# Rescheduling of weight start-up, LayerNorm statistics, transposes and the scan in a hand-synchronised eight-core LayerNorm, ternary-weight and recurrence kernel

A Trainium2 kernel in raw Bass for eight cores, reviewed for correctness before it was run.

## The reference

~~~python
import numpy as np
import jax
import jax.numpy as jnp
def _softmax(x, axis=-1):
    return jax.nn.softmax(x, axis=axis)
def _gelu(x):
    return jax.nn.gelu(x, approximate=True)
def _silu(x):
    return jax.nn.silu(x)
def _sigmoid(x):
    return jax.nn.sigmoid(x)
def _layernorm(x, axis=-1, eps=1e-5):
    m = jnp.mean(x, axis=axis, keepdims=True)
    v = jnp.var(x, axis=axis, keepdims=True)
    return (x - m) / jnp.sqrt(v + eps)
def _scatter_add(tgt, idx, src, axis=0):
    return tgt.at[idx].add(src)
def _segment_sum(src, seg, n):
    return jax.ops.segment_sum(src, seg, n)
kernel_name = 'mk_prb_d1_jaxref_2048_1448e3'
def setup_inputs(seed: int = 0):
    np.random.seed(seed)
    _w = jnp.asarray
    def _L0_attn_setup():
        import jax, jax.numpy as jnp
        import numpy as np
        B, T, D, S = (8, 4096, 2048, 64)
        key = jax.random.key(seed)
        ks = jax.random.split(key, 7)
        sd_in = 1.0 / np.sqrt(D)
        sd_s = 1.0 / np.sqrt(S)
        x = jax.random.normal(ks[0], (B, T, D), jnp.float32)
        Wa = jax.random.uniform(ks[1], (S, D), jnp.float32, -sd_in, sd_in)
        ba = jax.random.uniform(ks[2], (S,), jnp.float32, -sd_in, sd_in)
        Wb = jax.random.uniform(ks[3], (S, D), jnp.float32, -sd_in, sd_in)
        bb = jax.random.uniform(ks[4], (S,), jnp.float32, -sd_in, sd_in)
        Wout = jax.random.uniform(ks[5], (D, S), jnp.float32, -sd_s, sd_s)
        bout = jax.random.uniform(ks[6], (D,), jnp.float32, -sd_s, sd_s)
        return {'x': x, 'Wa': Wa, 'ba': ba, 'Wb': Wb, 'bb': bb, 'Wout': Wout, 'bout': bout}
    _L0_attn_in = _L0_attn_setup()
    def _L0_ffn_setup():
        import jax, jax.numpy as jnp
        import numpy as np
        B, S, D_IN, D_OUT = (4, 2048, 2048, 2048)
        EPS = 1e-10
        key = jax.random.key(seed)
        kx, kw, kb = jax.random.split(key, 3)
        x = jax.random.normal(kx, (B, S, D_IN), dtype=jnp.float32)
        weight = jax.random.normal(kw, (D_OUT, D_IN), dtype=jnp.float32) * 0.02
        bias = jax.random.normal(kb, (D_OUT,), dtype=jnp.float32) * 0.02
        return {'x': x, 'weight': weight, 'bias': bias}
    _L0_ffn_in = _L0_ffn_setup()
    _d = {
        "L0_attn_x": _L0_attn_in["x"],
        "L0_attn_Wa": _L0_attn_in["Wa"],
        "L0_attn_ba": _L0_attn_in["ba"],
        "L0_attn_Wb": _L0_attn_in["Wb"],
        "L0_attn_bb": _L0_attn_in["bb"],
        "L0_attn_Wout": _L0_attn_in["Wout"],
        "L0_attn_bout": _L0_attn_in["bout"],
        "L0_ffn_weight": _L0_ffn_in["weight"],
        "L0_ffn_bias": _L0_ffn_in["bias"],
    }
    _x0 = _d["L0_attn_x"]
    _d["L0_attn_x"] = jax.random.normal(jax.random.fold_in(jax.random.key(seed), 1), (8, 4096, 2048), dtype=_x0.dtype)
    del _x0
    return _d
def reference(L0_attn_x, L0_attn_Wa, L0_attn_ba, L0_attn_Wb, L0_attn_bb, L0_attn_Wout, L0_attn_bout, L0_ffn_weight, L0_ffn_bias):
    def _L0_attn_ref(x, Wa, ba, Wb, bb, Wout, bout):
        import jax, jax.numpy as jnp
        import numpy as np
        B, T, D, S = (8, 4096, 2048, 64)
        a = jnp.tanh(jnp.einsum('btd,sd->bts', x, Wa) + ba)
        b = jnp.tanh(jnp.einsum('btd,sd->bts', x, Wb) + bb)
        def step(h, ab):
            at, bt = ab
            h = at * h + bt
            return (h, h)
        h0 = jnp.zeros((x.shape[0], Wa.shape[0]), x.dtype)
        _, hs = jax.lax.scan(step, h0, (jnp.swapaxes(a, 0, 1), jnp.swapaxes(b, 0, 1)))
        hs = jnp.swapaxes(hs, 0, 1)
        return x + jnp.einsum('bts,ds->btd', hs, Wout) + bout
    def _L0_ffn_ref(x, weight, bias):
        import jax, jax.numpy as jnp
        import numpy as np
        B, S, D_IN, D_OUT = (4, 2048, 2048, 2048)
        EPS = 1e-10
        scale = jnp.mean(jnp.abs(weight))
        w_t = jnp.clip(jnp.round(weight / (scale + EPS)), -1.0, 1.0)
        w_ste = weight + jax.lax.stop_gradient(w_t * scale - weight)
        return jnp.einsum('bsi,oi->bso', x, w_ste) + bias
    x = L0_attn_x
    xn = _layernorm(x, axis=-1)
    x = x + _L0_attn_ref(xn, L0_attn_Wa, L0_attn_ba, L0_attn_Wb, L0_attn_bb, L0_attn_Wout, L0_attn_bout) + _L0_ffn_ref(xn, L0_ffn_weight, L0_ffn_bias)
    return x
~~~

## The kernel before

This version passed the check below.

~~~python
import numpy as np
from contextlib import ExitStack
import concourse.bass as bass
import concourse.mybir as mybir
from concourse.bass_utils import run_bass_kernel_spmd
F32 = mybir.dt.float32
BF16 = mybir.dt.bfloat16
F16 = mybir.dt.float16
I32 = mybir.dt.int32
I16 = mybir.dt.int16
AF = mybir.ActivationFunctionType
OP = mybir.AluOpType
AX = mybir.AxisListType
T, D, S = 4096, 2048, 64
TT = 128
NT = T // TT
NCH = D // 128
NQ = 4
QW = D // NQ
NBANK = 6
NP = NT // 2
HD = D // 2
HC = NCH // 2
NSX = 6
MAGIC = 0x5F3759DF
INV_WN = 1.0 / (D * D)
EPS_W = 1e-10
EPS_LN = 1e-5
ABS_ACT = [c for c in range(NCH - 1) if c % 2 == 0]
ABS_DVE = [c for c in range(NCH - 1) if c % 2 == 1]
N_AA = len(ABS_ACT) + 1
N_AD = len(ABS_DVE) + 1
RND_DVE = [0, 3, 6, 9, 12, 15]
RND_ACT = [c for c in range(NCH) if c not in RND_DVE]
PLAIN = [(t, q) for t in range(3) for q in range(NQ)] + [(3, 2), (3, 3), (3, 0), (3, 1)]
NPL = len(PLAIN)
SLOTS = [("X", "A11", "B11", None, 0, 0), ("Z", "A12", "B21", "ha0", 0, 0),
         ("X", "S2", "T2", None, 1, 0), ("Y", "S3", "T3", None, 1, 1),
         ("X", "S1", "T1", "hb1", 1, 1), ("Y", "A22", "T4", "hb0", 1, 0),
         ("X", "S4", "B22", "hd", 0, 1)]
NSL = 2 * len(SLOTS)
def unit_no(p, k):
    return NPL + NSL * (p - 2) + k + 1
def last_use(t):
    if t < 4:
        return 1 + max(i for i, (tt, _) in enumerate(PLAIN) if tt == t)
    return unit_no(t // 2, 3 if t % 2 == 0 else 11)
ORD = list(range(6)) + [t for n in range(3, NP) for t in (2 * n + 1, 2 * n)]
POS = {t: i for i, t in enumerate(ORD)}
TURNED = 6
def build():
    nc = bass.Bass("TRN2", target_bir_lowering=False)
    x_d = nc.dram_tensor("x", [T, D], F32, kind="ExternalInput").ap()
    wt_d = nc.dram_tensor("wt", [D, D], F32, kind="ExternalInput").ap()
    wab_d = nc.dram_tensor("wab", [128, NCH * 128], F32, kind="ExternalInput").ap()
    bab_d = nc.dram_tensor("bab", [128, 1], F32, kind="ExternalInput").ap()
    wo_d = nc.dram_tensor("wo", [S, D], F32, kind="ExternalInput").ap()
    bo_d = nc.dram_tensor("bo", [1, D], F32, kind="ExternalInput").ap()
    bi_d = nc.dram_tensor("bi", [1, D], F32, kind="ExternalInput").ap()
    idn_d = nc.dram_tensor("idn", [128, 128], F16, kind="ExternalInput").ap()
    y_d = nc.dram_tensor("y", [T, D], F32, kind="ExternalOutput").ap()
    with ExitStack() as est:
        e = est.enter_context
        def sb(name, shape, dt):
            return e(nc.sbuf_tensor(name, shape, dt))
        def sem(name):
            return e(nc.semaphore(name))
        wbuf = sb("wbuf", [128, NCH * D], F32)
        wab = sb("wab_s", [128, NCH * 128], BF16)
        wocv = sb("wocv", [65, D], BF16)
        sx = sb("sx", [128, NSX * D], F32)
        xnT = sb("xnT", [128, 4 * D], F16)
        hA = sb("hA", [65, 4 * TT], BF16)
        hD = sb("hD", [128, 2 * TT], BF16)
        sa = sb("sa", [64, 2 * TT], F32)
        sb0 = sb("sb0", [64, 2 * TT], F32)
        hs = sb("hs", [64, 2 * TT], F32)
        h_in = sb("h_in", [64, 1], F32)
        bab = sb("bab_s", [128, 1], F32)
        sidn = sb("sidn", [128, 128], F16)
        ones = sb("ones", [128, 128], F32)
        acc_a = sb("acc_a", [128, N_AA], F32)
        acc_d = sb("acc_d", [128, N_AD], F32)
        tot = sb("tot", [128, 1], F32)
        scl = sb("scl", [128, 1], F32)
        inv = sb("inv", [128, 1], F32)
        ninv = sb("ninv", [128, 1], F32)
        bst = sb("bst", [128, 2 * 24], F32)
        mv = sb("mv", [128, 4 * 2], F32)
        msq = sb("msq", [128, 1], F32)
        uu = sb("uu", [128, 1], F32)
        yr = sb("yr", [128, 4], F32)
        p1r = sb("p1r", [128, 4], F32)
        nmr = sb("nmr", [128, 4], F32)
        magic = sb("magic", [128, 1], I32)
        two_i = sb("two_i", [128, 1], I32)
        shi = sb("shi", [128, 1], I32)
        pu = e(nc.psum_tensor("pu", [128, NBANK * QW], F32))
        ptr = e(nc.psum_tensor("ptr", [128, 1024], F16))
        pab = e(nc.psum_tensor("pab", [128, 512], F32))
        s_x = [sem(f"s_x{i}") for i in range(NSX)]
        s_st = [sem(f"s_st{i}") for i in range(NSX)]
        s_w = [sem(f"s_w{c}") for c in range(NCH)]
        s_idn = sem("s_idn")
        s_bab = sem("s_bab")
        s_bo = sem("s_bo")
        s_bi = sem("s_bi")
        s_wabl = sem("s_wabl")
        s_wol = sem("s_wol")
        s_wo2 = sem("s_wo2")
        s_brow = sem("s_brow")
        s_ms = sem("s_ms")
        s_aa = sem("s_aa")
        s_ad = sem("s_ad")
        s_sum = sem("s_sum")
        s_inv = sem("s_inv")
        s_hrow = sem("s_hrow")
        s_rnd = sem("s_rnd")
        s_rnv = sem("s_rnv")
        s_tern = sem("s_tern")
        s_T = sem("s_T")
        s_S = sem("s_S")
        s_mv = sem("s_mv")
        s_stats = sem("s_stats")
        s_xnb = sem("s_xnb")
        s_tr = sem("s_tr")
        s_xnT = sem("s_xnT")
        s_dt = sem("s_dt")
        s_ab = sem("s_ab")
        s_tanh = sem("s_tanh")
        s_scan = sem("s_scan")
        s_hsb = sem("s_hsb")
        s_unit = sem("s_unit")
        s_ev = sem("s_ev")
        s_v = sem("s_v")
        block = e(nc.Block())
        def wslot(c):
            return wbuf[:, c * D:(c + 1) * D]
        wh = wbuf[:, :].bitcast(F16)
        def wpart(c, lo, hi):
            return wh[:, 2 * D * c + lo:2 * D * c + hi]
        def wpair(c, lo, hi):
            return wh[:, 2 * D * c:2 * D * (c + 2)].rearrange(
                "p (c w) -> p c w", c=2)[:, :, lo:hi]
        wint = xnT[:, 3 * D:4 * D].bitcast(I16)
        wo2 = wpart(5, HD, D).bitcast(BF16)
        xnb = wpair(6, HD, D)
        def xs(t, lo=0, hi=D):
            return sx[:, (t % NSX) * D + lo:(t % NSX) * D + hi]
        def xT(t, lo=0, hi=D):
            return xnT[:, (t % 4) * D + lo:(t % 4) * D + hi]
        def bank(b):
            return pu[:, b * QW:(b + 1) * QW]
        def sfac(n, i):
            c = {1: 0, 2: 1, 3: 2, 4: 3 + n % 2}[i]
            return wpart(c, HD, D)
        def left(p, name, c):
            if name == "A11":
                return xT(2 * p, 128 * c, 128 * (c + 1))
            if name == "A12":
                return xT(2 * p, HD + 128 * c, HD + 128 * (c + 1))
            if name == "A22":
                return xT(2 * p + 1, HD + 128 * c, HD + 128 * (c + 1))
            return sfac(p, int(name[1]))[:, 128 * c:128 * (c + 1)]
        def right(name, c, h):
            slot, lo = {"B11": (0, 0), "B21": (HC, 0), "B22": (HC, HD),
                        "T1": (0, D), "T2": (0, D + HD),
                        "T3": (HC, D), "T4": (HC, D + HD)}[name]
            return wpart(slot + c, lo + h * QW, lo + (h + 1) * QW)
        def slot_bank(p, k):
            x0, z0 = (0, 4) if p % 2 == 0 else (4, 0)
            return {"X": x0, "Y": 2, "Z": z0}[SLOTS[k // 2][0]] + k % 2
        def target(p, k):
            _, _, _, _, tile, half = SLOTS[k // 2]
            return 2 * p + tile, half * HD + (k % 2) * QW
        @block.sync
        def _(sync):
            def load(t):
                if t >= NSX:
                    sync.wait_ge(s_st[t % NSX], 32 * (t // NSX))
                sync.dma_start(out=xs(t), in_=x_d[TT * t:TT * (t + 1), :]
                               ).then_inc(s_x[t % NSX], 16)
            def store(t, lo, hi, evicted, inc=16):
                sync.wait_ge(s_ev, evicted)
                sync.dma_start(out=y_d[TT * t:TT * (t + 1), lo:hi], in_=xs(t, lo, hi)
                               ).then_inc(s_st[t % NSX], 16)
            def turn(t):
                sync.wait_ge(s_xnb, POS[t] + 1)
                sync.wait_ge(s_unit, last_use(t - 4))
                for half in range(2):
                    sync.dma_start_transpose(
                        out=xT(t, half * HD, (half + 1) * HD).rearrange(
                            "p (c w) -> p c w", c=HC),
                        in_=xnb[:, half, :]).then_inc(s_dt, 16)
            load(0)
            load(1)
            for c in range(NCH):
                sync.dma_start(out=wslot(c),
                               in_=wt_d[128 * c:128 * (c + 1), :]
                               ).then_inc(s_w[c], 16)
            load(2)
            load(3)
            sync.wait_ge(s_brow, 1)
            load(4)
            load(5)
            for t in range(4):
                store(t, 0, HD, last_use(t))
                store(t, HD, D, last_use(t))
                if t == 1:
                    load(7)
                    load(6)
            for p in range(2, NP):
                n = p + 1
                if n < NP:
                    turn(ORD[2 * n])
                if p + 2 < NP:
                    load(2 * p + 5)
                    load(2 * p + 4)
                if n < NP:
                    turn(ORD[2 * n + 1])
                a, b = 2 * p, 2 * p + 1
                store(a, 0, HD, unit_no(p, 3))
                store(b, HD, D, unit_no(p, 9))
                store(b, 0, HD, unit_no(p, 11))
                if p + 1 < NP:
                    store(a, HD, D, unit_no(p, 13))
                else:
                    store(a, HD, HD + QW, unit_no(p, 12))
                    store(a, HD + QW, D, unit_no(p, 13))
            for i in range(NSX):
                tiles = len(range(i, NT, NSX))
                more = 16 if i == (NT - 2) % NSX else 0
                sync.wait_ge(s_st[i], 32 * tiles + more)
        @block.scalar
        def _(scalar):
            scalar.dma_start(out=sidn[:, :], in_=idn_d[:, :]).then_inc(s_idn, 16)
            scalar.dma_start(out=bab[:, :], in_=bab_d[:, :]).then_inc(s_bab, 16)
            scalar.dma_start(out=xs(4)[64:65, :], in_=bo_d[:, :]).then_inc(s_bo, 16)
            scalar.dma_start(out=xs(5)[64:65, :], in_=bi_d[:, :]).then_inc(s_bi, 16)
            def norm(t):
                scalar.wait_ge(s_stats, POS[t] + 1)
                if t == 3:
                    scalar.wait_ge(s_tern, NCH)
                elif 4 <= t < TURNED:
                    scalar.wait_ge(s_unit, last_use(t - 4))
                i = t % 4
                if t < TURNED:
                    scalar.activation(xT(t), xs(t), AF.Identity, bias=nmr[:, i:i + 1],
                                      scale=yr[:, i:i + 1]).then_inc(s_xnb, 1)
                    return
                if POS[t] == TURNED:
                    scalar.wait_ge(s_T, 8)
                    scalar.wait_ge(s_unit, 14)
                else:
                    scalar.wait_ge(s_dt, 32 * (POS[t] - TURNED))
                two = xs(t).rearrange("p (h w) -> p h w", h=2)
                scalar.activation(xnb, two, AF.Identity, bias=nmr[:, i:i + 1],
                                  scale=yr[:, i:i + 1]).then_inc(s_xnb, 1)
            def resid(t):
                scalar.wait_ge(s_xnb, POS[t] + 1)
                i = t % 4
                scalar.activation(xs(t), xs(t), AF.Identity, bias=nmr[:, i:i + 1],
                                  scale=p1r[:, i:i + 1]).then_inc(s_v, 1)
            def evict_T(t, half):
                scalar.wait_ge(s_tr, 2 * POS[t] + half + 1)
                scalar.copy(xT(t, half * HD, (half + 1) * HD), ptr[:, :]
                            ).then_inc(s_xnT, 1)
            def gates(n):
                scalar.wait_ge(s_ab, n + 1)
                if n >= 1:
                    scalar.wait_ge(s_scan, n)
                scalar.activation(sa[:, :], pab[0:64, 0:2 * TT], AF.Tanh,
                                  bias=bab[0:64, :])
                scalar.activation(sb0[:, :], pab[64:128, 0:2 * TT], AF.Tanh,
                                  bias=bab[64:128, :]).then_inc(s_tanh, 1)
            def states(n):
                scalar.wait_ge(s_scan, n + 1)
                if n >= 2:
                    scalar.wait_ge(s_unit, 8 * (n - 1) if n < 4 else
                                   unit_no(n - 2, NSL - 1))
                i = n % 2
                if n >= 2:
                    scalar.activation(hD[0:64, i * TT:(i + 1) * TT], hs[:, 0:TT],
                                      AF.Identity, bias=0.0, scale=inv[0:64, :])
                    scalar.activation(hD[64:128, i * TT:(i + 1) * TT], hs[:, TT:2 * TT],
                                      AF.Identity, bias=0.0, scale=ninv[0:64, :])
                scalar.activation(hA[0:64, 2 * i * TT:2 * (i + 1) * TT], hs[:, :],
                                  AF.Identity, bias=0.0, scale=inv[0:64, :]
                                  ).then_inc(s_hsb, 1)
            def absum(c, i, lo, hi):
                scalar.wait_ge(s_w[c], 16)
                if i >= 1:
                    scalar.wait_ge(s_aa, i)
                scalar.activation(pu[:, 0:hi - lo],
                                  wbuf[:, c * D + lo:c * D + hi], AF.Abs,
                                  accum_out=acc_a[:, i:i + 1]).then_inc(s_aa, 1)
            absum(0, 0, 0, D)
            norm(0)
            norm(1)
            absum(2, 1, 0, D)
            evict_T(0, 0)
            evict_T(0, 1)
            evict_T(1, 0)
            evict_T(1, 1)
            for i, c in enumerate(ABS_ACT):
                if i >= 2:
                    absum(c, i, 0, D)
                if i == 3:
                    resid(0)
                    resid(1)
            absum(NCH - 1, N_AA - 1, 0, D // 2)
            scalar.wait_ge(s_inv, 1)
            scalar.wait_ge(s_bab, 16)
            for i, c in enumerate(RND_ACT):
                scalar.activation(wslot(c).bitcast(I16)[:, 0:D], wslot(c), AF.Identity,
                                  bias=0.0, scale=inv[:, :]).then_inc(s_rnd, 1)
                if i == 5:
                    gates(0)
                elif i == 8:
                    states(0)
            for n in range(1, NP):
                f, s = ORD[2 * n], ORD[2 * n + 1]
                norm(f)
                if n < TURNED // 2:
                    evict_T(f, 0)
                    norm(s)
                    evict_T(f, 1)
                    resid(f)
                    evict_T(s, 0)
                    evict_T(s, 1)
                else:
                    resid(f)
                    norm(s)
                resid(s)
                gates(n)
                states(n)
        @block.vector
        def _(vector):
            vector.memset(ones[:, :], 1.0)
            vector.memset(h_in[:, :], 0.0).then_inc(s_ms, 1)
            def stats(t):
                vector.wait_ge(s_x[t % NSX], 16 * (t // NSX + 1))
                lo = (t % 2) * 24
                for q in range(4):
                    vector.bn_stats(bst[:, lo + 6 * q:lo + 6 * q + 6],
                                    xs(t, 512 * q, 512 * (q + 1)))
                vector.drain()
                i = 2 * (t % 4)
                vector.bn_aggr(mv[:, i:i + 2], bst[:, lo:lo + 24]).then_inc(s_mv, 1)
            def scan(n):
                vector.wait_ge(s_tanh, n + 1)
                if n >= 1:
                    vector.wait_ge(s_hsb, n)
                vector.tensor_tensor_scan(hs[:, :], sa[:, :], sb0[:, :], h_in[:, 0:1],
                                          OP.mult, OP.add).then_inc(s_scan, 1)
                vector.drain()
                vector.tensor_copy(h_in[:, 0:1], hs[:, 2 * TT - 1:2 * TT])
            def add_to(out, b):
                vector.scalar_tensor_tensor(out, bank(b), scl[:, :], out,
                                            OP.mult, OP.add).then_inc(s_ev, 1)
            def plain(u):
                t, q = PLAIN[u]
                vector.wait_ge(s_v, POS[t] + 1)
                vector.wait_ge(s_unit, u + 1)
                add_to(xs(t, q * QW, (q + 1) * QW), u % NBANK)
            def take(p, k):
                t, lo = target(p, k)
                vector.wait_ge(s_v, POS[t] + 1)
                before = [j for j in range(k) if target(p, j) == (t, lo)]
                if before:
                    vector.wait_ge(s_ev, unit_no(p, before[-1]))
                vector.wait_ge(s_unit, unit_no(p, k))
                add_to(xs(t, lo, lo + QW), slot_bank(p, k))
            def absum(c, i, lo, hi):
                vector.wait_ge(s_w[c], 16)
                vector.tensor_reduce(acc_d[:, i:i + 1],
                                     wbuf[:, c * D + lo:c * D + hi], axis=AX.X,
                                     op=OP.add, apply_absolute_value=True
                                     ).then_inc(s_ad, 1)
            def ternary(c):
                of = wint if c in RND_DVE else wslot(c).bitcast(I16)[:, 0:D]
                if c in RND_DVE:
                    vector.wait_ge(s_rnv, RND_DVE.index(c) + 1)
                else:
                    vector.wait_ge(s_rnd, RND_ACT.index(c) + 1)
                vector.tensor_scalar(wpart(c, 0, D), of, -1.0, 1.0,
                                     OP.max, OP.min).then_inc(s_tern, 1)
            def rounded(c):
                if c > 0:
                    vector.wait_ge(s_tern, RND_DVE[RND_DVE.index(c) - 1] + 1)
                vector.tensor_scalar(wint, wslot(c), inv[:, :], None,
                                     OP.mult).then_inc(s_rnv, 1)
            def t1(c):
                vector.tensor_tensor(wpair(c, D, D + HD), wpair(c, HD, D),
                                     wpair(c, 0, HD), OP.subtract).then_inc(s_T, 1)
            def t3(c):
                vector.tensor_tensor(wpair(HC + c, D, D + HD), wpair(HC + c, HD, D),
                                     wpair(c, HD, D), OP.subtract).then_inc(s_T, 1)
            def t2(c):
                vector.tensor_tensor(wpair(c, D + HD, 2 * D), wpair(HC + c, D, D + HD),
                                     wpair(c, 0, HD), OP.add).then_inc(s_T, 1)
            def t4(c):
                vector.tensor_tensor(wpair(HC + c, D + HD, 2 * D), wpair(HC + c, 0, HD),
                                     wpair(c, D + HD, 2 * D), OP.subtract
                                     ).then_inc(s_T, 1)
            def s13(n):
                a, b = 2 * n, 2 * n + 1
                if n < TURNED // 2:
                    vector.wait_ge(s_xnT, 4 * n + 4)
                else:
                    vector.wait_ge(s_dt, 32 * (2 * n + 2 - TURNED))
                vector.tensor_tensor(sfac(n, 1), xT(b, 0, HD), xT(b, HD, D), OP.add
                                     ).then_inc(s_S, 1)
                vector.tensor_tensor(sfac(n, 3), xT(a, 0, HD), xT(b, 0, HD), OP.subtract
                                     ).then_inc(s_S, 1)
            def s2(n):
                vector.wait_ge(s_S, 4 * (n - 2) + 2)
                vector.tensor_tensor(sfac(n, 2), sfac(n, 1), xT(2 * n, 0, HD),
                                     OP.subtract).then_inc(s_S, 1)
            def s4(n):
                vector.wait_ge(s_S, 4 * (n - 2) + 3)
                vector.tensor_tensor(sfac(n, 4), xT(2 * n, HD, D), sfac(n, 2),
                                     OP.subtract).then_inc(s_S, 1)
            stats(0)
            stats(1)
            vector.wait_ge(s_bo, 16)
            vector.wait_ge(s_bi, 16)
            vector.tensor_tensor(wocv[64:65, :], xs(4)[64:65, :], xs(5)[64:65, :],
                                 OP.add).then_inc(s_brow, 1)
            for i, c in enumerate(ABS_DVE):
                absum(c, i, 0, D)
            absum(NCH - 1, N_AD - 1, D // 2, D)
            vector.wait_ge(s_sum, 1)
            vector.reduce_sum(tot[:, :], pab[:, 256:256 + N_AA + N_AD], axis=AX.X)
            vector.drain()
            vector.tensor_scalar(scl[:, :], tot[:, :], INV_WN, EPS_W, OP.mult, OP.add)
            vector.drain()
            vector.reciprocal(inv[:, :], scl[:, :]).then_inc(s_inv, 1)
            vector.drain()
            rounded(0)
            for c in range(NCH):
                ternary(c)
                if c == 3:
                    stats(2)
                elif c == 6:
                    stats(3)
                elif c == 10:
                    scan(0)
                elif c == 13:
                    vector.tensor_scalar(ninv[:, :], inv[:, :], -1.0, None, OP.mult
                                         ).then_inc(s_inv, 1)
                if c + 2 in RND_DVE:
                    rounded(c + 2)
            for u in range(6):
                plain(u)
            for c in range(0, HC, 2):
                t1(c)
            plain(6)
            plain(7)
            stats(4)
            scan(1)
            t3(0)
            t3(2)
            plain(8)
            plain(9)
            stats(5)
            t3(4)
            t3(6)
            plain(10)
            plain(11)
            vector.wait_ge(s_T, 8)
            for c in range(0, HC, 2):
                t2(c)
            plain(12)
            plain(13)
            stats(ORD[6])
            plain(14)
            plain(15)
            s13(2)
            s2(2)
            s4(2)
            scan(2)
            stats(ORD[7])
            for p in range(2, NP):
                n, m = p + 1, p + 2
                take(p, 0)
                take(p, 1)
                if p == 2:
                    vector.wait_ge(s_T, 12)
                    t4(0)
                    t4(2)
                take(p, 2)
                take(p, 3)
                if p == 2:
                    t4(4)
                    t4(6)
                take(p, 4)
                take(p, 5)
                if m < NP:
                    stats(ORD[2 * m])
                take(p, 6)
                take(p, 7)
                if m < NP:
                    stats(ORD[2 * m + 1])
                take(p, 8)
                take(p, 9)
                if n < NP:
                    s13(n)
                take(p, 10)
                if n < NP:
                    s2(n)
                take(p, 11)
                if n < NP:
                    s4(n)
                    scan(n)
                take(p, 12)
                take(p, 13)
        @block.tensor
        def _(tensor):
            used = {}
            def turn(t, half):
                if half == 0:
                    tensor.wait_ge(s_xnb, POS[t] + 1)
                if POS[t] > 0 or half > 0:
                    tensor.wait_ge(s_xnT, 2 * POS[t] + half)
                for c in range(8):
                    lo = half * HD + 128 * c
                    ins = tensor.transpose(ptr[:, 128 * c:128 * (c + 1)],
                                           xT(t, lo, lo + 128), sidn[:, :])
                ins.then_inc(s_tr, 1)
            def gate(n):
                if n < TURNED // 2:
                    tensor.wait_ge(s_xnT, 4 * n + 4)
                else:
                    tensor.wait_ge(s_dt, 32 * (2 * n + 2 - TURNED))
                if n >= 1:
                    tensor.wait_ge(s_tanh, n)
                two = xnT[:, (2 * n % 4) * D:(2 * n % 4 + 2) * D].rearrange(
                    "p (t w) -> p t w", t=2)
                for c in range(NCH):
                    ins = tensor.matmul(pab[:, 0:2 * TT], wab[:, 128 * c:128 * (c + 1)],
                                        two[:, :, 128 * c:128 * (c + 1)],
                                        start=(c == 0), stop=(c == NCH - 1))
                ins.then_inc(s_ab, 1)
            def plain_part(u, lo, hi):
                t, q = PLAIN[u]
                b = u % NBANK
                if lo == 0:
                    if b in used:
                        tensor.wait_ge(s_ev, used[b])
                    used[b] = u + 1
                for c in range(lo, hi):
                    tensor.matmul(bank(b), xT(t, 128 * c, 128 * (c + 1)),
                                  wpart(c, q * QW, (q + 1) * QW), start=(c == 0),
                                  stop=False)
            def plain_mix(u):
                t, q = PLAIN[u]
                tensor.wait_ge(s_hsb, t // 2 + 1)
                tensor.matmul(bank(u % NBANK), hA[:, (t % 4) * TT:(t % 4 + 1) * TT],
                              wocv[:, q * QW:(q + 1) * QW], start=False, stop=True
                              ).then_inc(s_unit, 1)
            def plain(u):
                plain_part(u, 0, NCH)
                plain_mix(u)
            def slot(p, k):
                _, lname, rname, state, _, _ = SLOTS[k // 2]
                b = slot_bank(p, k)
                h = k % 2
                tensor.wait_ge(s_ev, used[b])
                used[b] = unit_no(p, k)
                if p == 2 and rname[0] == "T":
                    tensor.wait_ge(s_T, {"1": 4, "3": 8, "2": 12, "4": 16}[rname[1]])
                if lname[0] == "S":
                    tensor.wait_ge(s_S, 4 * (p - 2) + {"1": 1, "3": 2, "2": 3, "4": 4
                                                       }[lname[1]])
                fresh = lname in ("A11", "A12", "S3")
                for c in range(HC):
                    ins = tensor.matmul(bank(b), left(p, lname, c), right(rname, c, h),
                                        start=(fresh and c == 0),
                                        stop=(state is None and c == HC - 1),
                                        skip_group_check=not fresh)
                i = p % 2
                if state is not None:
                    tensor.wait_ge(s_hsb, p + 1)
                if state == "ha0":
                    ins = tensor.matmul(bank(b), hA[:, 2 * i * TT:(2 * i + 1) * TT],
                                        wocv[:, h * QW:(h + 1) * QW],
                                        start=False, stop=True,
                                        skip_group_check=not fresh)
                elif state == "hb0":
                    ins = tensor.matmul(bank(b), hA[:, (2 * i + 1) * TT:2 * (i + 1) * TT],
                                        wocv[:, h * QW:(h + 1) * QW],
                                        start=False, stop=True,
                                        skip_group_check=not fresh)
                elif state == "hb1":
                    ins = tensor.matmul(bank(b), hA[:, (2 * i + 1) * TT:2 * (i + 1) * TT],
                                        wocv[:, HD + h * QW:HD + (h + 1) * QW],
                                        start=False, stop=True,
                                        skip_group_check=not fresh)
                elif state == "hd":
                    if p == 2:
                        tensor.wait_ge(s_wo2, 32)
                    ins = tensor.matmul(bank(b), hD[:, i * TT:(i + 1) * TT],
                                        wo2[:, h * QW:(h + 1) * QW],
                                        start=False, stop=True,
                                        skip_group_check=not fresh)
                ins.then_inc(s_unit, 1)
            tensor.wait_ge(s_idn, 16)
            turn(0, 0)
            turn(0, 1)
            turn(1, 0)
            turn(1, 1)
            def busy(n):
                for _ in range(n):
                    tensor.matmul(bank(5), xnT[:, 0:128], xnT[:, 0:QW], start=True,
                                  stop=True)
            tensor.wait_ge(s_ms, 1)
            tensor.wait_ge(s_xnT, 4)
            tensor.wait_ge(s_w[NCH - 2], 16)
            busy(8)
            tensor.wait_ge(s_aa, N_AA)
            tensor.matmul(pab[:, 256:256 + N_AA], ones[:, :], acc_a[:, :],
                          start=True, stop=True)
            tensor.wait_ge(s_ad, N_AD)
            tensor.matmul(pab[:, 256 + N_AA:256 + N_AA + N_AD], ones[:, :],
                          acc_d[:, :], start=True, stop=True).then_inc(s_sum, 1)
            busy(10)
            for c in range(NCH):
                tensor.wait_ge(s_tern, c + 1)
                for u in range(6):
                    plain_part(u, c, c + 1)
                if c == 3:
                    tensor.wait_ge(s_wabl, 16)
                    gate(0)
            tensor.wait_ge(s_brow, 1)
            tensor.wait_ge(s_hrow, 1)
            tensor.wait_ge(s_wol, 16)
            for u in range(6):
                plain_mix(u)
            turn(2, 0)
            plain(6)
            turn(2, 1)
            plain_part(7, 0, HC)
            turn(3, 0)
            plain_part(7, HC, NCH)
            plain_mix(7)
            turn(3, 1)
            plain_part(8, 0, NCH)
            gate(1)
            plain_part(9, 0, NCH)
            plain_mix(8)
            plain_mix(9)
            plain(10)
            plain(11)
            turn(4, 0)
            plain(12)
            turn(4, 1)
            plain(13)
            turn(5, 0)
            plain(14)
            turn(5, 1)
            plain(15)
            gate(2)
            for p in range(2, NP):
                n = p + 1
                for k in range(NSL):
                    slot(p, k)
                    if n < NP and k == 8:
                        gate(n)
        @block.gpsimd
        def _(g):
            g.memset(magic[:, :], MAGIC)
            g.memset(two_i[:, :], 2)
            def chain(t):
                i = t % 4
                m = mv[:, 2 * i:2 * i + 1]
                r = yr[:, i:i + 1]
                g.wait_ge(s_mv, POS[t] + 1)
                if t >= 4:
                    g.wait_ge(s_xnb, POS[t - 4] + 1)
                    g.wait_ge(s_v, POS[t - 4] + 1)
                g.drain()
                g.tensor_scalar(uu[:, :], mv[:, 2 * i + 1:2 * i + 2], EPS_LN, None,
                                OP.add)
                g.drain()
                g.tensor_tensor(shi[:, :], uu[:, :].bitcast(I32), two_i[:, :],
                                OP.divide)
                g.drain()
                g.tensor_tensor(r.bitcast(I32), magic[:, :], shi[:, :], OP.subtract)
                for _i in range(3):
                    g.drain()
                    g.tensor_tensor(msq[:, :], r, r, OP.mult)
                    g.drain()
                    g.tensor_tensor(msq[:, :], msq[:, :], uu[:, :], OP.mult)
                    g.drain()
                    g.tensor_scalar(msq[:, :], msq[:, :], -0.5, 1.5, OP.mult, OP.add)
                    g.drain()
                    g.tensor_tensor(r, r, msq[:, :], OP.mult)
                g.drain()
                g.tensor_tensor(nmr[:, i:i + 1], m, r, OP.mult)
                g.tensor_scalar(p1r[:, i:i + 1], r, 1.0, None, OP.add)
                g.drain()
                g.tensor_scalar(nmr[:, i:i + 1], nmr[:, i:i + 1], -1.0, None, OP.mult)
                g.drain().then_inc(s_stats, 1)
            chain(0)
            chain(1)
            g.wait_ge(s_w[NCH - 3], 16)
            g.dma_start(out=wab[:, :], in_=wab_d[:, :]).then_inc(s_wabl, 16)
            g.dma_start(out=wocv[0:64, :], in_=wo_d[:, :]).then_inc(s_wol, 16)
            g.wait_ge(s_inv, 1)
            for i in range(4):
                g.tensor_scalar(hA[64:65, i * TT:(i + 1) * TT], ones[64:65, :],
                                inv[64:65, :], None, OP.mult)
            g.drain().then_inc(s_hrow, 1)
            for t in ORD[2:6]:
                chain(t)
            g.wait_ge(s_unit, 14)
            g.wait_ge(s_T, 8)
            g.dma_start(out=wo2[0:64, :], in_=wo_d[:, HD:D]).then_inc(s_wo2, 16)
            g.dma_start(out=wo2[64:128, :], in_=wo_d[:, HD:D]).then_inc(s_wo2, 16)
            for t in ORD[6:]:
                chain(t)
    return nc
_CACHE = {}
def kernel(L0_attn_x, L0_attn_Wa, L0_attn_ba, L0_attn_Wb, L0_attn_bb,
           L0_attn_Wout, L0_attn_bout, L0_ffn_weight, L0_ffn_bias):
    f32 = np.float32
    x = np.ascontiguousarray(np.asarray(L0_attn_x, dtype=f32))
    wab = np.concatenate([np.asarray(L0_attn_Wa, dtype=f32),
                          np.asarray(L0_attn_Wb, dtype=f32)], axis=0)
    wab = np.ascontiguousarray(wab.reshape(128, NCH, 128).transpose(2, 1, 0)
                               ).reshape(128, NCH * 128)
    bab = np.concatenate([np.asarray(L0_attn_ba, dtype=f32),
                          np.asarray(L0_attn_bb, dtype=f32)]).reshape(128, 1)
    wo = np.ascontiguousarray(np.asarray(L0_attn_Wout, dtype=f32).T)
    bo = np.asarray(L0_attn_bout, dtype=f32).reshape(1, D)
    wt = np.ascontiguousarray(np.asarray(L0_ffn_weight, dtype=f32).T)
    bi = np.asarray(L0_ffn_bias, dtype=f32).reshape(1, D)
    if "nc" not in _CACHE:
        _CACHE["nc"] = build()
    nc = _CACHE["nc"]
    idn = np.eye(128, dtype=f32).astype(np.float16)
    shared = dict(wab=wab, bab=bab, wo=wo, bo=bo, bi=bi, wt=wt, idn=idn)
    in_maps = [dict(shared, x=np.ascontiguousarray(x[b])) for b in range(8)]
    res = run_bass_kernel_spmd(nc, in_maps, core_ids=list(range(8)))
    out = np.stack([np.asarray(res.results[b]["y"]) for b in range(8)], axis=0)
    return out.astype(np.float32, copy=False)
~~~

## The change

The change shortens the start-up and tightens the steady loop. The last weight chunk arrives as two DMAs so the absolute-value sum can begin on its first half. The two sets of partial sums share one tensor and one matmul, and chunk 0 is rounded and clipped in halves so the first matmuls start sooner. GpSimd computes inverse deviations for tile pairs 0-1, 2-3 and 4-5 in one chain each. In the loop the odd tile of the next pair is normalised and transposed ahead, while the gate matmul and the scan move earlier in each pair.

~~~diff
--- before.py
+++ after.py
@@ -27,10 +27,10 @@
 EPS_W = 1e-10
 EPS_LN = 1e-5
 ABS_ACT = [c for c in range(NCH - 1) if c % 2 == 0]
 ABS_DVE = [c for c in range(NCH - 1) if c % 2 == 1]
-N_AA = len(ABS_ACT) + 1
-N_AD = len(ABS_DVE) + 1
+N_AA = len(ABS_ACT) + 2
+N_AD = len(ABS_DVE) + 2
 RND_DVE = [0, 3, 6, 9, 12, 15]
 RND_ACT = [c for c in range(NCH) if c not in RND_DVE]
 PLAIN = [(t, q) for t in range(3) for q in range(NQ)] + [(3, 2), (3, 3), (3, 0), (3, 1)]
 NPL = len(PLAIN)
@@ -78,30 +78,30 @@
         h_in = sb("h_in", [64, 1], F32)
         bab = sb("bab_s", [128, 1], F32)
         sidn = sb("sidn", [128, 128], F16)
         ones = sb("ones", [128, 128], F32)
-        acc_a = sb("acc_a", [128, N_AA], F32)
-        acc_d = sb("acc_d", [128, N_AD], F32)
+        acc = sb("acc", [128, N_AA + N_AD], F32)
         tot = sb("tot", [128, 1], F32)
         scl = sb("scl", [128, 1], F32)
         inv = sb("inv", [128, 1], F32)
         ninv = sb("ninv", [128, 1], F32)
         bst = sb("bst", [128, 2 * 24], F32)
         mv = sb("mv", [128, 4 * 2], F32)
-        msq = sb("msq", [128, 1], F32)
-        uu = sb("uu", [128, 1], F32)
+        msq = sb("msq", [128, 2], F32)
+        uu = sb("uu", [128, 2], F32)
         yr = sb("yr", [128, 4], F32)
         p1r = sb("p1r", [128, 4], F32)
         nmr = sb("nmr", [128, 4], F32)
-        magic = sb("magic", [128, 1], I32)
-        two_i = sb("two_i", [128, 1], I32)
-        shi = sb("shi", [128, 1], I32)
+        magic = sb("magic", [128, 2], I32)
+        two_i = sb("two_i", [128, 2], I32)
+        shi = sb("shi", [128, 2], I32)
         pu = e(nc.psum_tensor("pu", [128, NBANK * QW], F32))
         ptr = e(nc.psum_tensor("ptr", [128, 1024], F16))
         pab = e(nc.psum_tensor("pab", [128, 512], F32))
         s_x = [sem(f"s_x{i}") for i in range(NSX)]
         s_st = [sem(f"s_st{i}") for i in range(NSX)]
         s_w = [sem(f"s_w{c}") for c in range(NCH)]
+        s_wl = sem("s_wl")
         s_idn = sem("s_idn")
         s_bab = sem("s_bab")
         s_bo = sem("s_bo")
         s_bi = sem("s_bi")
@@ -193,12 +193,17 @@
                             "p (c w) -> p c w", c=HC),
                         in_=xnb[:, half, :]).then_inc(s_dt, 16)
             load(0)
             load(1)
-            for c in range(NCH):
+            for c in range(NCH - 1):
                 sync.dma_start(out=wslot(c),
                                in_=wt_d[128 * c:128 * (c + 1), :]
                                ).then_inc(s_w[c], 16)
+            c = NCH - 1
+            sync.dma_start(out=wbuf[:, c * D:c * D + HD],
+                           in_=wt_d[128 * c:128 * (c + 1), 0:HD]).then_inc(s_w[c], 16)
+            sync.dma_start(out=wbuf[:, c * D + HD:(c + 1) * D],
+                           in_=wt_d[128 * c:128 * (c + 1), HD:D]).then_inc(s_wl, 16)
             load(2)
             load(3)
             sync.wait_ge(s_brow, 1)
             load(4)
@@ -208,20 +213,22 @@
                 store(t, HD, D, last_use(t))
                 if t == 1:
                     load(7)
                     load(6)
+            turn(7)
             for p in range(2, NP):
-                n = p + 1
+                n, m = p + 1, p + 2
+                a, b = 2 * p, 2 * p + 1
+                if m < NP:
+                    load(2 * m + 1)
                 if n < NP:
-                    turn(ORD[2 * n])
-                if p + 2 < NP:
-                    load(2 * p + 5)
-                    load(2 * p + 4)
-                if n < NP:
-                    turn(ORD[2 * n + 1])
-                a, b = 2 * p, 2 * p + 1
+                    turn(2 * n)
+                if m < NP:
+                    load(2 * m)
                 store(a, 0, HD, unit_no(p, 3))
                 store(b, HD, D, unit_no(p, 9))
+                if m < NP:
+                    turn(2 * m + 1)
                 store(b, 0, HD, unit_no(p, 11))
                 if p + 1 < NP:
                     store(a, HD, D, unit_no(p, 13))
                 else:
@@ -237,11 +244,11 @@
             scalar.dma_start(out=bab[:, :], in_=bab_d[:, :]).then_inc(s_bab, 16)
             scalar.dma_start(out=xs(4)[64:65, :], in_=bo_d[:, :]).then_inc(s_bo, 16)
             scalar.dma_start(out=xs(5)[64:65, :], in_=bi_d[:, :]).then_inc(s_bi, 16)
             def norm(t):
-                scalar.wait_ge(s_stats, POS[t] + 1)
+                scalar.wait_ge(s_stats, POS[t] + 1 if t >= TURNED else t // 2 * 2 + 2)
                 if t == 3:
-                    scalar.wait_ge(s_tern, NCH)
+                    scalar.wait_ge(s_tern, NCH + 1)
                 elif 4 <= t < TURNED:
                     scalar.wait_ge(s_unit, last_use(t - 4))
                 i = t % 4
                 if t < TURNED:
@@ -288,13 +295,15 @@
                                   AF.Identity, bias=0.0, scale=inv[0:64, :]
                                   ).then_inc(s_hsb, 1)
             def absum(c, i, lo, hi):
                 scalar.wait_ge(s_w[c], 16)
+                if hi > HD and lo > 0:
+                    scalar.wait_ge(s_wl, 16)
                 if i >= 1:
                     scalar.wait_ge(s_aa, i)
                 scalar.activation(pu[:, 0:hi - lo],
                                   wbuf[:, c * D + lo:c * D + hi], AF.Abs,
-                                  accum_out=acc_a[:, i:i + 1]).then_inc(s_aa, 1)
+                                  accum_out=acc[:, i:i + 1]).then_inc(s_aa, 1)
             absum(0, 0, 0, D)
             norm(0)
             norm(1)
             absum(2, 1, 0, D)
@@ -307,34 +316,37 @@
                     absum(c, i, 0, D)
                 if i == 3:
                     resid(0)
                     resid(1)
-            absum(NCH - 1, N_AA - 1, 0, D // 2)
+            absum(NCH - 1, N_AA - 2, 0, QW)
+            absum(NCH - 1, N_AA - 1, HD, HD + QW)
             scalar.wait_ge(s_inv, 1)
             scalar.wait_ge(s_bab, 16)
             for i, c in enumerate(RND_ACT):
                 scalar.activation(wslot(c).bitcast(I16)[:, 0:D], wslot(c), AF.Identity,
                                   bias=0.0, scale=inv[:, :]).then_inc(s_rnd, 1)
-                if i == 5:
+                if i == 7:
                     gates(0)
-                elif i == 8:
-                    states(0)
+            states(0)
             for n in range(1, NP):
-                f, s = ORD[2 * n], ORD[2 * n + 1]
-                norm(f)
+                a, b = 2 * n, 2 * n + 1
                 if n < TURNED // 2:
-                    evict_T(f, 0)
-                    norm(s)
-                    evict_T(f, 1)
-                    resid(f)
-                    evict_T(s, 0)
-                    evict_T(s, 1)
+                    norm(a)
+                    evict_T(a, 0)
+                    norm(b)
+                    evict_T(a, 1)
+                    resid(a)
+                    evict_T(b, 0)
+                    evict_T(b, 1)
+                    resid(b)
                 else:
-                    resid(f)
-                    norm(s)
-                resid(s)
+                    norm(a)
+                    resid(a)
                 gates(n)
                 states(n)
+                if TURNED // 2 <= n + 1 < NP:
+                    norm(b + 2)
+                    resid(b + 2)
         @block.vector
         def _(vector):
             vector.memset(ones[:, :], 1.0)
             vector.memset(h_in[:, :], 0.0).then_inc(s_ms, 1)
@@ -372,23 +384,24 @@
                 vector.wait_ge(s_unit, unit_no(p, k))
                 add_to(xs(t, lo, lo + QW), slot_bank(p, k))
             def absum(c, i, lo, hi):
                 vector.wait_ge(s_w[c], 16)
-                vector.tensor_reduce(acc_d[:, i:i + 1],
+                if hi > HD and lo > QW:
+                    vector.wait_ge(s_wl, 16)
+                vector.tensor_reduce(acc[:, N_AA + i:N_AA + i + 1],
                                      wbuf[:, c * D + lo:c * D + hi], axis=AX.X,
                                      op=OP.add, apply_absolute_value=True
                                      ).then_inc(s_ad, 1)
             def ternary(c):
                 of = wint if c in RND_DVE else wslot(c).bitcast(I16)[:, 0:D]
                 if c in RND_DVE:
-                    vector.wait_ge(s_rnv, RND_DVE.index(c) + 1)
+                    vector.wait_ge(s_rnv, RND_DVE.index(c) + 2)
                 else:
                     vector.wait_ge(s_rnd, RND_ACT.index(c) + 1)
                 vector.tensor_scalar(wpart(c, 0, D), of, -1.0, 1.0,
                                      OP.max, OP.min).then_inc(s_tern, 1)
             def rounded(c):
-                if c > 0:
-                    vector.wait_ge(s_tern, RND_DVE[RND_DVE.index(c) - 1] + 1)
+                vector.wait_ge(s_tern, RND_DVE[RND_DVE.index(c) - 1] + 2)
                 vector.tensor_scalar(wint, wslot(c), inv[:, :], None,
                                      OP.mult).then_inc(s_rnv, 1)
             def t1(c):
                 vector.tensor_tensor(wpair(c, D, D + HD), wpair(c, HD, D),
@@ -428,60 +441,70 @@
             vector.tensor_tensor(wocv[64:65, :], xs(4)[64:65, :], xs(5)[64:65, :],
                                  OP.add).then_inc(s_brow, 1)
             for i, c in enumerate(ABS_DVE):
                 absum(c, i, 0, D)
-            absum(NCH - 1, N_AD - 1, D // 2, D)
+            absum(NCH - 1, N_AD - 2, QW, HD)
+            absum(NCH - 1, N_AD - 1, HD + QW, D)
             vector.wait_ge(s_sum, 1)
             vector.reduce_sum(tot[:, :], pab[:, 256:256 + N_AA + N_AD], axis=AX.X)
             vector.drain()
             vector.tensor_scalar(scl[:, :], tot[:, :], INV_WN, EPS_W, OP.mult, OP.add)
             vector.drain()
             vector.reciprocal(inv[:, :], scl[:, :]).then_inc(s_inv, 1)
             vector.drain()
-            rounded(0)
+            for lo in (0, HD):
+                vector.tensor_scalar(wint[:, lo:lo + HD], wslot(0)[:, lo:lo + HD],
+                                     inv[:, :], None, OP.mult).then_inc(s_rnv, 1)
+            for i, lo in enumerate((0, HD)):
+                vector.wait_ge(s_rnv, 2)
+                vector.tensor_scalar(wpart(0, lo, lo + HD), wint[:, lo:lo + HD],
+                                     -1.0, 1.0, OP.max, OP.min).then_inc(s_tern, 1)
             for c in range(NCH):
-                ternary(c)
+                if c > 0:
+                    ternary(c)
                 if c == 3:
                     stats(2)
                 elif c == 6:
                     stats(3)
-                elif c == 10:
+                elif c == 13:
                     scan(0)
-                elif c == 13:
+                elif c == 9:
                     vector.tensor_scalar(ninv[:, :], inv[:, :], -1.0, None, OP.mult
                                          ).then_inc(s_inv, 1)
                 if c + 2 in RND_DVE:
                     rounded(c + 2)
             for u in range(6):
                 plain(u)
+            stats(4)
+            stats(5)
             for c in range(0, HC, 2):
                 t1(c)
             plain(6)
             plain(7)
-            stats(4)
             scan(1)
             t3(0)
             t3(2)
             plain(8)
             plain(9)
-            stats(5)
             t3(4)
             t3(6)
             plain(10)
             plain(11)
+            stats(ORD[6])
+            stats(ORD[7])
             vector.wait_ge(s_T, 8)
-            for c in range(0, HC, 2):
-                t2(c)
+            t2(0)
             plain(12)
+            t2(2)
             plain(13)
-            stats(ORD[6])
+            t2(4)
+            t2(6)
             plain(14)
-            plain(15)
             s13(2)
             s2(2)
             s4(2)
+            plain(15)
             scan(2)
-            stats(ORD[7])
             for p in range(2, NP):
                 n, m = p + 1, p + 2
                 take(p, 0)
                 take(p, 1)
@@ -496,14 +519,16 @@
                     t4(6)
                 take(p, 4)
                 take(p, 5)
                 if m < NP:
-                    stats(ORD[2 * m])
+                    stats(2 * m + 1)
                 take(p, 6)
                 take(p, 7)
                 if m < NP:
-                    stats(ORD[2 * m + 1])
+                    stats(2 * m)
                 take(p, 8)
+                if n < NP:
+                    scan(n)
                 take(p, 9)
                 if n < NP:
                     s13(n)
                 take(p, 10)
@@ -511,9 +536,8 @@
                     s2(n)
                 take(p, 11)
                 if n < NP:
                     s4(n)
-                    scan(n)
                 take(p, 12)
                 take(p, 13)
         @block.tensor
         def _(tensor):
@@ -616,21 +640,31 @@
                                   stop=True)
             tensor.wait_ge(s_ms, 1)
             tensor.wait_ge(s_xnT, 4)
             tensor.wait_ge(s_w[NCH - 2], 16)
-            busy(8)
+            busy(5)
+            tensor.wait_ge(s_w[NCH - 1], 16)
+            busy(4)
+            tensor.wait_ge(s_wl, 16)
+            busy(2)
             tensor.wait_ge(s_aa, N_AA)
-            tensor.matmul(pab[:, 256:256 + N_AA], ones[:, :], acc_a[:, :],
-                          start=True, stop=True)
             tensor.wait_ge(s_ad, N_AD)
-            tensor.matmul(pab[:, 256 + N_AA:256 + N_AA + N_AD], ones[:, :],
-                          acc_d[:, :], start=True, stop=True).then_inc(s_sum, 1)
-            busy(10)
+            tensor.matmul(pab[:, 256:256 + N_AA + N_AD], ones[:, :], acc[:, :],
+                          start=True, stop=True).then_inc(s_sum, 1)
+            busy(6)
             for c in range(NCH):
-                tensor.wait_ge(s_tern, c + 1)
-                for u in range(6):
-                    plain_part(u, c, c + 1)
-                if c == 3:
+                if c == 0:
+                    tensor.wait_ge(s_tern, 1)
+                    for u in (0, 1, 4, 5):
+                        plain_part(u, 0, 1)
+                    tensor.wait_ge(s_tern, 2)
+                    for u in (2, 3):
+                        plain_part(u, 0, 1)
+                else:
+                    tensor.wait_ge(s_tern, c + 2)
+                    for u in range(6):
+                        plain_part(u, c, c + 1)
+                if c == 6:
                     tensor.wait_ge(s_wabl, 16)
                     gate(0)
             tensor.wait_ge(s_brow, 1)
             tensor.wait_ge(s_hrow, 1)
@@ -650,77 +684,76 @@
             plain_part(9, 0, NCH)
             plain_mix(8)
             plain_mix(9)
             plain(10)
+            turn(4, 0)
             plain(11)
-            turn(4, 0)
+            turn(4, 1)
             plain(12)
-            turn(4, 1)
+            turn(5, 0)
             plain(13)
-            turn(5, 0)
+            turn(5, 1)
             plain(14)
-            turn(5, 1)
+            gate(2)
             plain(15)
-            gate(2)
             for p in range(2, NP):
                 n = p + 1
                 for k in range(NSL):
                     slot(p, k)
-                    if n < NP and k == 8:
+                    if n < NP and k == 6:
                         gate(n)
         @block.gpsimd
         def _(g):
             g.memset(magic[:, :], MAGIC)
             g.memset(two_i[:, :], 2)
-            def chain(t):
-                i = t % 4
-                m = mv[:, 2 * i:2 * i + 1]
-                r = yr[:, i:i + 1]
-                g.wait_ge(s_mv, POS[t] + 1)
-                if t >= 4:
-                    g.wait_ge(s_xnb, POS[t - 4] + 1)
-                    g.wait_ge(s_v, POS[t - 4] + 1)
+            def chain(first, last):
+                k = last - first + 1
+                i = first % 4
+                both = mv[:, 2 * i:2 * (i + k)].rearrange("p (t s) -> p s t", s=2)
+                r = yr[:, i:i + k]
+                u, m, h = uu[:, 0:k], msq[:, 0:k], shi[:, 0:k]
+                g.wait_ge(s_mv, POS[last] + 1)
+                if last >= 4:
+                    g.wait_ge(s_xnb, POS[last - 4] + 1)
+                    g.wait_ge(s_v, POS[last - 4] + 1)
                 g.drain()
-                g.tensor_scalar(uu[:, :], mv[:, 2 * i + 1:2 * i + 2], EPS_LN, None,
-                                OP.add)
+                g.tensor_scalar(u, both[:, 1, :], EPS_LN, None, OP.add)
                 g.drain()
-                g.tensor_tensor(shi[:, :], uu[:, :].bitcast(I32), two_i[:, :],
-                                OP.divide)
+                g.tensor_tensor(h, u.bitcast(I32), two_i[:, 0:k], OP.divide)
                 g.drain()
-                g.tensor_tensor(r.bitcast(I32), magic[:, :], shi[:, :], OP.subtract)
+                g.tensor_tensor(r.bitcast(I32), magic[:, 0:k], h, OP.subtract)
                 for _i in range(3):
                     g.drain()
-                    g.tensor_tensor(msq[:, :], r, r, OP.mult)
+                    g.tensor_tensor(m, r, r, OP.mult)
                     g.drain()
-                    g.tensor_tensor(msq[:, :], msq[:, :], uu[:, :], OP.mult)
+                    g.tensor_tensor(m, m, u, OP.mult)
                     g.drain()
-                    g.tensor_scalar(msq[:, :], msq[:, :], -0.5, 1.5, OP.mult, OP.add)
+                    g.tensor_scalar(m, m, -0.5, 1.5, OP.mult, OP.add)
                     g.drain()
-                    g.tensor_tensor(r, r, msq[:, :], OP.mult)
+                    g.tensor_tensor(r, r, m, OP.mult)
                 g.drain()
-                g.tensor_tensor(nmr[:, i:i + 1], m, r, OP.mult)
-                g.tensor_scalar(p1r[:, i:i + 1], r, 1.0, None, OP.add)
+                g.tensor_tensor(nmr[:, i:i + k], both[:, 0, :], r, OP.mult)
+                g.tensor_scalar(p1r[:, i:i + k], r, 1.0, None, OP.add)
                 g.drain()
-                g.tensor_scalar(nmr[:, i:i + 1], nmr[:, i:i + 1], -1.0, None, OP.mult)
-                g.drain().then_inc(s_stats, 1)
-            chain(0)
-            chain(1)
-            g.wait_ge(s_w[NCH - 3], 16)
+                g.tensor_scalar(nmr[:, i:i + k], nmr[:, i:i + k], -1.0, None, OP.mult)
+                g.drain().then_inc(s_stats, k)
+            chain(0, 1)
+            g.wait_ge(s_wl, 16)
             g.dma_start(out=wab[:, :], in_=wab_d[:, :]).then_inc(s_wabl, 16)
             g.dma_start(out=wocv[0:64, :], in_=wo_d[:, :]).then_inc(s_wol, 16)
             g.wait_ge(s_inv, 1)
             for i in range(4):
                 g.tensor_scalar(hA[64:65, i * TT:(i + 1) * TT], ones[64:65, :],
                                 inv[64:65, :], None, OP.mult)
             g.drain().then_inc(s_hrow, 1)
-            for t in ORD[2:6]:
-                chain(t)
+            chain(2, 3)
+            chain(4, 5)
             g.wait_ge(s_unit, 14)
             g.wait_ge(s_T, 8)
             g.dma_start(out=wo2[0:64, :], in_=wo_d[:, HD:D]).then_inc(s_wo2, 16)
             g.dma_start(out=wo2[64:128, :], in_=wo_d[:, HD:D]).then_inc(s_wo2, 16)
-            for t in ORD[6:]:
-                chain(t)
+            for t in ORD[TURNED:]:
+                chain(t, t)
     return nc
 _CACHE = {}
 def kernel(L0_attn_x, L0_attn_Wa, L0_attn_ba, L0_attn_Wb, L0_attn_bb,
            L0_attn_Wout, L0_attn_bout, L0_ffn_weight, L0_ffn_bias):
~~~

## The check

The check is the build for the chip, then a run in the instruction-level simulator with its race detector on. The run must end, and the outputs must be finite and agree with the reference within bounds. The ways it can end:

A. it passes
B. a data race: two accesses to the same memory (SBUF, PSUM or DRAM) that nothing orders, a PSUM bank conflict among them
C. a semaphore race: a wait that different increments can meet, or an increment or clear that is not ordered with a wait and can change what the wait sees
D. deadlock or hang: instructions wait on each other for ever, whether the build finds the cycle, the simulator stops, or the run times out
E. NaN or inf turns up in an output or on the way
F. wrong values: finite, but they differ from the reference by more than the check allows
G. a read of memory that was never written or still holds another tile's data, or an access out of bounds
H. the build refuses the kernel: no space, an operand or instruction that the hardware rules do not allow, or a check of the builder such as low-precision accumulation
I. the chip stops the program with an error

## The review, before the run

**Split last weight chunk.** `s_w[15]` covers columns 0:1024 and `s_wl` covers 1024:2048.
- ScalarE reads 0:512, then HD:HD+512 behind `hi > HD and lo > 0`.
- VectorE reads 512:1024, then 1536:2048 behind `lo > QW`.
- Whole-chunk calls have `lo=0` and wait only on their own `s_w[c]`.

Rounding follows `s_inv`, which is after all of these reads. Safe.

**`acc`.** N_AA = 8+2 = 10 and N_AD = 7+2 = 9. ScalarE writes columns 0–9 and VectorE writes 10–18. TensorE waits for `s_aa` 10 and `s_ad` 9, then fills `pab[:, 256:275]`, exactly the range that is reduced. The columns are disjoint, so sharing one tensor adds no conflict.

**Chunk 0 in halves.** `s_rnv` reaches 2 before either clip, so `wpart(0, …)` overwrites `wslot(0)` only after both halves were read. After chunk c, `s_tern` is c+2.
- Units 0, 1, 4 and 5 use quarters 0 and 1 and wait for 1. Units 2 and 3 use quarters 2 and 3 and wait for 2.
- `ternary(3)` waits for `s_rnv` 3, and chunk 15 waits for 7 of 7.
- `norm(3)`, which overwrites `wint`, waits for NCH+1 = 17, the final value.

**Paired chains.** `s_stats` goes 2, 4, 6, then rises by one per tile. `norm` waits 2, 2, 4, 4, 6, 6, then POS+1.
- Strided `both[:, 1, :]` is the variance and `both[:, 0, :]` the mean.
- `chain(4, 5)` waits for `s_xnb` and `s_v` at 2, which frees slots 0 and 1 of `yr`, `nmr` and `p1r`.
- `stats(4)` and `stats(5)` follow `plain(5)`, whose `s_v` 2 implies `chain(0, 1)` finished.
- `stats(7)` and `stats(6)` follow `plain(11)`, whose `s_v` 3 implies `norm(2)`, hence `s_stats` 4 and the end of `chain(2, 3)`.

The increment of 2 on a drain is the only new instruction form.

**Turned tiles.** ScalarE normalises in the order 7, 6, 9, 8, …, and the stats, chains and turns match `POS`. `turn(9)` overwrites tile 5's slot after `last_use(5)` = 28, the final A22 slot. `turn(2n)` runs after sync has waited for the previous pair's `s_ev` of slot 13, so `s2` and `s4` have finished reading. `xnb` is rewritten only when `s_dt` shows every earlier turn complete. There are 26 turns, so gate 15's 832 is met.

**Cycles in the loop.** At pair p, `scan(n)` after `take(p, 8)` needs gates(n), which needs `gate(n)` after slot 6. That gate needs `turn(2n)` at the start of sync's trip, and `norm(2n)` needs the odd turn of the trip before. None of these waits on a later take. `turn(2m+1)` needs `norm(2m+1)` after states(n) and unit slot 11; both are reachable. `load(2m)` precedes `stats(2m)` and needs only the previous pair's stores.

**Start-up cycles.** `gate(0)` after chunk 6 needs `s_tern` 8. `gates(0)` follows ScalarE's eighth rounding. `scan(0)` follows `ternary(13)`, and `states(0)` follows all roundings. PE mixes wait for `s_hsb` 1. No loop.

**S factors.** `s13(2)` now precedes `plain(15)`. It overwrites quarters 2 and 3 of chunks 0 and 2, last read by unit index 13. VectorE has already passed `plain(14)`, which waits for `s_unit` 15, and index 15 reads quarter 1. Its `s_xnT` 12 needs only `turn(5, 1)`, before `plain(14)` on TensorE.

**Scan state.** `h_in` is copied after a drain. Later scans come after stats drains or waits on VectorE's own `s_ev`. `hs`, `sa` and `hA` keep their guards.

**PSUM.** `busy` stays in bank 5 while ScalarE's scratch uses banks 0–3. `gate` still waits for `s_tanh` before rewriting `pab`.

**Space.** About 28 bytes per partition are added to roughly 206 KiB. The SBUF page of the Trainium skill gives about 208 KiB usable.

**Numerics.** The arithmetic is unchanged apart from the grouping of the sum.

The least trusted place is the cross-engine wait chain around `turn(2 * m + 1)` and `scan(n)`, followed by `then_inc(s_stats, k)` with k = 2.

Chances: A 0.87, B 0.04, C 0.01, D 0.03, E 0.005, F 0.01, G 0.005, H 0.025, I 0.005.

Forecast: A

## The result

The version passed the check. It also gave the right result on a Trainium2 chip.

## Why

The check ended with correct outputs and no race reported, and a Trainium2 run gave the right result. The code orders the riskiest places as follows. No run with a part left out is shown, so each slip named below is not run.

**Shifted counts on `s_tern` and `s_rnv`.** Chunk 0 now adds 2 to each, so every later count moves up by one.
- TensorE waits with `tensor.wait_ge(s_tern, c + 2)`. The old `c + 1` would already be met by `ternary(c - 1)`, and the matmul could read chunk c before it was clipped.
- `norm(3)` waits for `s_tern` at `NCH + 1` = 17. The old 16 is reached after `ternary(14)`, while `ternary(15)` still reads `wint`, the memory that `xT(3)` overwrites, so by itself it would not cover that read; here `evict_T(2, 0)`, ahead of `norm(3)` on ScalarE, already stands behind TensorE's wait for 17.
- `ternary(c)` waits for `RND_DVE.index(c) + 2`, that is 3 for chunk 3 and 7 for chunk 15. Exactly 7 increments exist.

**Split last chunk.** ScalarE's call with lo=1024, hi=1536 meets `hi > HD and lo > 0`. VectorE's call with lo=1536 meets `hi > HD and lo > QW`. The other two calls stay below column 1024 and need only `s_w[15]`. A condition that missed either upper call could let that call read columns still in flight.

**Shared `acc`.** ScalarE writes columns 0–9 and VectorE 10–18. The one matmul waits for `s_aa` 10 and `s_ad` 9, and the reduction reads the same 19 columns. Without the second wait, the sum could take unwritten columns.

**Paired chains.** `g.drain().then_inc(s_stats, k)` gives 2, 4, 6 and then steps of 1. `norm` waits for `t // 2 * 2 + 2` up to tile 5 and for `POS[t] + 1` afterwards. The chain waits on `last`, so both tiles of a pair have their statistics.

**Odd tile turned a trip ahead.** `turn(2 * m + 1)` overwrites the slot of tile 2p+1. `last_use` makes it wait for slot 11 of pair p, the second A22 slot. The S factors made from that tile were finished earlier, because slots 6 to 9 wait on `s_S`. `turn(2 * n)` also overwrites a tile that `s4` read. Its unit wait names only slot 3, but from the second trip on sync has already waited for `s_ev` of the previous pair's slot 13, which follows that `s4`. In the first trip it overwrites tile 2, which has no S factors.

**Order on the sync queue.** In a trip, sync has `load(2 * m)` before `turn(2 * m + 1)`. VectorE has `stats(2 * m)` before `scan(n)`. ScalarE has `states(n)` before `norm(b + 2)`, which is tile 2m+1. Were the turn placed before that load, sync would wait for the norm, ScalarE for `scan(n)`, and VectorE for the load behind the turn: a deadlock.

**Start-up order.** ScalarE has `gates(0)` after its eighth rounding and `states(0)` after the tenth. VectorE has `scan(0)` after `ternary(13)`, which needs `s_rnd` 9. Had `states(0)` stood directly after `gates(0)`, ScalarE would wait for a scan that waits for its ninth rounding.

**`s13(2)` before `plain(15)`.** It writes columns 1024:2048 of chunks 0 and 2. VectorE has passed unit 15 by then, and the last plain unit reads columns 512:1024.

The runs do not show which of these waits are stricter than needed, nor how much any move saves.

## On a chip

A simulator pass leaves open what depends on real timing. Here a Trainium2 run also gave the right result, which backs the drains and waits in the code but does not prove every timing; how many runs were made is not shown.

## The review in hindsight

The forecast of A was right. What supported it was following the counts with numbers ("After chunk c, `s_tern` is c+2", 17 for `norm(3)`, 832 for the last gate), together with the check that no step in the loop waits on a later `take`.

Two statements were loose. "The increment of 2 on a drain is the only new instruction form" overlooks the stride-2 view `both`, now fed to GpSimd; the result clears both. "`turn(2n)` runs after sync has waited for the previous pair's `s_ev` of slot 13" does not hold in the first trip, where the previous pair was made by plain units and has no slots. That trip is safe because `turn(6)` overwrites tile 2, which `s2` and `s4` never read.

The cycle argument said no step waits on a later take, but did not name the order that matters on sync, `load(2 * m)` before `turn(2 * m + 1)`.

## What to carry to other kernels

When one step is split in two and both halves increment the same semaphore, recount every wait on it: the per-step waits, the final-value waits that guard reused memory, and the waits on other engines. When work moves across an in-order queue, write down for each engine which instruction stands before which, and follow the waits round once for the first trip and once for a steady trip. A wait that names too early a use can still be safe because an earlier wait on the same queue covers it; find that line before relying on it.
